# A change to a kernel

A Trainium2 kernel in raw Bass. Each change is traced through the code before it is run; then its result is given, and at the end why.

## The inputs

From the reference program:

~~~python
kernel_name = 'mk_vit_tower_cls_d1_tok_img512_r4_8c1fb7'
~~~

The reference program's inputs, by name, type and shape:

~~~text
x: float32 [32, 1, 128, 128]
cls_tok: float32 [1, 1, 128]
L0_tok_W1_w: float32 [128, 256]
L0_tok_W1_b: float32 [128]
L0_tok_W1_sw: float32 [128, 256]
L0_tok_W1_sb: float32 [128]
L0_tok_W2_w: float32 [128, 256]
L0_tok_W2_b: float32 [128]
L0_tok_W2_sw: float32 [128, 256]
L0_tok_W2_sb: float32 [128]
L0_tok_W3_w: float32 [128, 128]
L0_tok_W3_b: float32 [128]
L0_tok_eps_in1: float32 [256]
L0_tok_eps_out1: float32 [128]
L0_tok_eps_in2: float32 [256]
L0_tok_eps_out2: float32 [128]
L0_attn_Wq: float32 [128, 128]
L0_attn_bq: float32 [128]
L0_attn_Wk: float32 [128, 128]
L0_attn_bk: float32 [128]
L0_attn_Wv: float32 [128, 128]
L0_attn_bv: float32 [128]
L0_attn_Wo: float32 [128, 128]
L0_attn_bo: float32 [128]
L0_attn_rel_k: float32 [137, 16]
L0_attn_rel_v: float32 [137, 16]
L0_ffn_Wr: float32 [8, 128]
L0_ffn_br: float32 [8]
L0_ffn_W1: float32 [8, 128, 256]
L0_ffn_b1: float32 [8, 256]
L0_ffn_W2: float32 [8, 256, 128]
L0_ffn_b2: float32 [8, 128]
~~~

## The kernel

This version passes the check below. Parts that the changes do not touch are left out, as marked.

~~~python
from contextlib import ExitStack
import numpy as np
import concourse.bass as bass
from concourse import mybir
ALU = mybir.AluOpType
ACT = mybir.ActivationFunctionType
AX_X = mybir.AxisListType.X
F32 = mybir.dt.float32
F32R = mybir.dt.float32r
P = 128
IMG = 32
NPATCH = 64
PAIRS = IMG // 2
TOK = IMG * NPATCH
C = 128
PIX = 256
H, HD = 8, 16
PJ = H // 2
QC = NPATCH + 1
E = 8
FH = 256
BLK = 512
NBLK = TOK // BLK
TPB = BLK // P
MAX_REL = 68
SCALE = 1.0 / float(np.sqrt(C))
# ... lines 27 to 36 stand in the diff
M_ALL = 331
IN_BANKS = (6, 7, 0, 1)
Y_BANKS = (3, 5, 4, 5)
OP_BANKS = (5, 6, 2, 3)
CLS = 128 + M_ALL
def constants():
    p = np.arange(P)[:, None]
# ... lines 44 to 49 left out
    pe = np.stack([np.sin(ang), np.cos(ang)], axis=-1).reshape(NPATCH, C)
    k[:, K_PE:K_PE + C] = np.concatenate([pe, pe], axis=0)
    k[:, K_E8:K_E8 + P] = p // HD == c % H
    k[:, K_VM:K_VM + P] = p % 2 == (c // HD) % 2
    k[:, K_E8T:K_E8T + P] = p % H == c // HD
    k[:, K_PM:K_PM + PJ] = p // 32 == np.arange(PJ)
    k[:, K_HP:K_HP + 2] = (p // HD) % 2 == np.arange(2)
# ... lines 57 to 62 stand in the diff
               Wr, br, fW1, fb1, fW2, fb2, out):
    with ExitStack() as ctx:
        def sb(name, cols, parts=P):
            return ctx.enter_context(nc.sbuf_tensor(name, [parts, cols], F32))
        def sem(name):
            return ctx.enter_context(nc.semaphore(name))
# ... lines 69 to 92 stand in the diff
        xi = region_e
# ... lines 94 to 107 stand in the diff
        misc = sb("misc", M_ALL)
        W3T = misc[:, M_W3:M_W3 + C]
        WrT = misc[:, M_WR:M_WR + E]
# ... lines 111 to 127 left out
        b2s = sb("b2s", C)
# ... lines 129 to 147 left out
        top = sb("top", 2 * H)
        ntop = sb("ntop", 2 * H)
        esum = sb("esum", 2 * H)
# ... lines 151 to 175 stand in the diff
        rstd_ok xn_ok xnT_ps xnT_ok xnTd_ok q_ps k_ps v_ps QT_ok KT_ok QP_ok KM_ok VBD_ok cls_ps clsv_ok a2_ps
# ... lines 177 to 183 stand in the diff
            n = [0]
            def link(ins):
                n[0] += 1
                ins.then_inc(S[name], 1)
# ... lines 188 to 202 stand in the diff
        @block.sync
        def _(sp_):
            xv = x.rearrange("(s b) o (i r) w -> s (b o i) (r w)", s=2, i=8)
            for half in range(2):
                sp_.dma_start(xraw[:, 0, half * 1024:(half + 1) * 1024],
                              xv[0, :, half * 1024:(half + 1) * 1024]).then_inc(S[f"d_x{half}"], 16)
            for r, b in ((V_EO1, eps_out1), (V_EO2, eps_out2), (V_B1, W1_b), (V_SB1, W1_sb), (V_B2, W2_b),
                         (V_SB2, W2_sb)):
                sp_.dma_start(rows[r:r + 1, :], b.unsqueeze(0)).then_inc(S["d_rows"], 16)
            for i, w in enumerate((W2_w, W2_sw)):
                sp_.dma_start(wprep[:, 2 + i, :], w).then_inc(S["d_w2"], 16)
            sp_.dma_start(xraw[:, 1, :], xv[1]).then_inc(S["d_x2"], 16)
            for i, w in enumerate((Wq, Wk, Wv, Wo)):
                sp_.dma_start(wqkvo[:, i * C:(i + 1) * C], w).then_inc(S["d_attn"], 16)
            for par in range(2):
                src = bass.AP(tensor=rel_v.tensor, offset=rel_v.offset + 5 * HD, ap=[[HD, NPATCH], [1, QC * HD]])
                sp_.dma_start(region_d[par:P:2, 3072:3072 + QC * HD], src).then_inc(S["d_rvd"], 16)
# ... lines 220 to 240 stand in the diff
            g.dma_start(clsr[0:IMG, :], cls_tok.rearrange("a b c -> (a b) c").to_broadcast([IMG, C]))\
                .then_inc(S["d_cls"], 16)
            g.dma_start(w3[:, :], W3_w).then_inc(S["d_w3"], 16)
            g.dma_start(rel_rows[:, 0:C].rearrange("p (h d) -> p h d", h=H),
                        relk8[4:132].to_broadcast([P, H, HD])).then_inc(S["d_rel"], 16)
            g.dma_start(rel_rows[0:1, C:2 * C].rearrange("p (h d) -> p h d", h=H),
                        relk8[132:133].to_broadcast([1, H, HD])).then_inc(S["d_rel"], 16)
            g.dma_start(rel_rows[0:65, 2 * C:3 * C].rearrange("p (h d) -> p h d", h=H),
                        relv8[4:69].to_broadcast([65, H, HD])).then_inc(S["d_rel"], 16)
            g.dma_start(wr[0:E, :], Wr).then_inc(S["d_rel"], 16)
# ... lines 251 to 257 stand in the diff
            bb = [P, BLK // NPATCH, NPATCH]
            def gated(n):
                pool.wait_ge(S["tanh_ok"], n + 1)
                b = slice(n * BLK, (n + 1) * BLK)
                g.tensor_tensor(gate[:, b], gate[:, b], sp[:, b], ALU.mult).then_inc(S["m_ok"], 1)
# ... lines 263 to 266 left out
            def masked_queries(n):
                b = slice(n * BLK, (n + 1) * BLK)
                pool.wait_ge(S["QT_ok"], n + 1)
                g.tensor_tensor(QPf[:, 0, b], QT[:, b], kc[:, K_PM:K_PM + 1].to_broadcast([P, BLK]), ALU.mult)\
                    .then_inc(S["QP0_ok"], 1)
            def class_key(n):
# ... lines 273 to 275 left out
                g.tensor_tensor(tc_[:, b].rearrange("p (b q) -> p b q", q=NPATCH),
                                QT[:, b].rearrange("p (b q) -> p b q", q=NPATCH),
                                kcq[:, :].unsqueeze(1).to_broadcast(bb), ALU.mult).then_inc(S["tc_ok"], 1)
# ... lines 279 to 294 left out
            for n in range(NBLK):
                b = slice(n * BLK, (n + 1) * BLK)
                pool.wait_ge(S["KM_ok"], n + 1)
# ... lines 298 to 304 stand in the diff
            ins.then_inc(S["h0o_ok"], 1)
            for p in range(PAIRS):
                pool.wait_ge(S["r_ok"], p + 1)
                e_, r_ = SP[p % 4], rsum[:, 8 * (p % 2):8 * (p % 2) + 8]
                js = PJ if p < PAIRS - 1 else PJ // 2
                ev = e_[:, 0:P * js].rearrange("p (j k s) -> p j k s", j=js, s=2)
                rv = r_[:, 0:2 * js].rearrange("p (j s) -> p j s", j=js).unsqueeze(2).to_broadcast([P, js, NPATCH, 2])
# ... lines 312 to 318 stand in the diff
                pool.wait_ge(S["x2T_ok"], n + 1)
                g.tensor_tensor(x_lo[:, b], xn2T[:, b], x_hi[:, b].bitcast(F32), ALU.subtract).then_inc(S["xlo_ok"], 1)
            def deviation2(n):
                m, w = (P, TPB) if n < NBLK else (IMG, 1)
# ... lines 323 to 327 left out
            deviation2(2)
            low(0)
# ... lines 330 to 335 stand in the diff
            link = chain(act, "act_c")
            a.dma_start(kc[:, :], consts).then_inc(S["d_const"], 16)
            for i, v in enumerate((eps_in1, eps_in2)):
                a.dma_start(ei[:, i * PIX:(i + 1) * PIX], v.unsqueeze(0).to_broadcast([P, PIX]))\
# ... lines 340 to 355 left out
            def tanh(n):
                b = slice(n * BLK, (n + 1) * BLK)
                a.activation(sp[:, b], sp[:, b], ACT.Tanh).then_inc(S["tanh_ok"], 1)
            def root_sign(i):
                b = slice(i * PIX, (i + 1) * PIX)
                link(a.activation(ei_root[:, b], ei[:, b], ACT.Abs))
                a.activation(ei_root[:, b], ei_root[:, b], ACT.Sqrt).then_inc(S["ei_act"], 1)
                a.activation(ei_sign[:, b], ei[:, b], ACT.Sign).then_inc(S["ei_act"], 1)
            a.preload_act_table_set("sqrt_and_others")
            for i, w in enumerate((W1_w, W1_sw)):
                a.dma_start(wprep[:, i, :], w).then_inc(S["d_w0"], 16)
# ... lines 367 to 376 left out
            a.activation(wnT[:, 0:256], bank[3][:, 0:256], ACT.Copy).then_inc(S["wnT_okA"], 1)
# ... lines 378 to 386 left out
            a.activation(misc[:, :], bank[2][:, 128:128 + M_ALL], ACT.Copy).then_inc(S["misc_ok"], 1)
# ... lines 388 to 393 left out
            def evac_xn(n):
                b = slice(n * BLK, (n + 1) * BLK)
                act.wait_ge(S["xnT_ps"], n + 1)
                a.activation(xnT[:, b], bank[2 + n % 2][:, :], ACT.Copy).then_inc(S["xnT_ok"], 1)
                a.activation(xnTd[:, b, :], bank[2 + n % 2][:, :].unsqueeze(2).to_broadcast([P, BLK, 2]),
                             ACT.Copy).then_inc(S["xnTd_ok"], 1)
# ... lines 400 to 424 left out
            for i in range(8):
# ... lines 426 to 429 left out
                if i % 2 == 1:
# ... lines 431 to 433 left out
                    a.activation(KT[:, b], KT[:, b], ACT.Copy, scale=clsv[:, 0:1]).then_inc(S["uc_ok"], 1)
            for i in range(1, PAIRS + 1):
# ... lines 436 to 448 left out
                for h in range(H):
# ... lines 450 to 452 left out
                last = a.activation(SP[p % 4][:, 512:520], SP[p % 4][:, 512:520], ACT.Exp)
                last.then_inc(S["e_ok"], 1)
# ... lines 455 to 460 stand in the diff
                a.activation(LR[:, n * BLK:n * BLK + m], bank[5 + n % 2][0:E, 0:m], ACT.Copy).then_inc(S["lr_ok"], 1)
            def evac_x2(n):
                m = BLK if n < NBLK else IMG
                act.wait_ge(S["x2T_ps"], n + 1)
# ... lines 465 to 477 stand in the diff
            for n in range(5):
                evac_x2(n)
                if n:
# ... lines 481 to 483 left out
                    gelu(2 * n - 2)
                    gelu(2 * n - 1)
# ... lines 486 to 500 stand in the diff
            link = chain(dve, "dve_c")
            def mark(ins):
                marks[0] += 1
                ins.then_inc(S["dve_m"], 1)
                return marks[0]
            def after(n):
                dve.wait_ge(S["dve_m"], n)
# ... lines 508 to 519 left out
            def clamp(n):
                b = slice(n * BLK, (n + 1) * BLK)
                dve.wait_ge(S["g_ps"], n + 1)
                v.tensor_scalar(sp[:, b], bank[4 + n % 2][:, :], nb[:, 0:1], 30.0, ALU.add, ALU.min).then_inc(S["tmin_ok"], 1)
# ... lines 524 to 532 left out
            for w in range(2):
# ... lines 534 to 541 left out
                v.tensor_tensor(wn[:, w, :], wn[:, w, :], wprep[:, 2 * w, :], ALU.add).then_inc(S["wn_ok"], 1)
            link(v.tensor_tensor(nb[:, 2:4], vecs[:, V_SB1:V_SB2 + 1:3], eo[:, 6:8], ALU.mult))
            v.tensor_tensor(nb[:, 0:2], nb[:, 2:4], vecs[:, V_B1:V_B2 + 1:3], ALU.add).then_inc(S["nb_ok"], 1)
# ... lines 545 to 549 left out
            v.tensor_scalar(clsn[0:1, 1:2], mv[0:1, 1:2], EPS, None, ALU.add).then_inc(S["ve_c"], 1)
# ... lines 551 to 556 left out
            v.tensor_scalar(clsn[0:1, :], clsr[0:1, :], mv[0:1, 0:1], sml[0:1, 0:1], ALU.subtract, ALU.mult)\
# ... lines 558 to 560 left out
            dve.wait_ge(S["d_rvd"], 32)
            for s in range(2):
# ... lines 563 to 569 stand in the diff
                dve.wait_ge(S["in_ps"], n + 1)
                dve.wait_ge(S["m_ok"], n + 1)
                v.scalar_tensor_tensor(xi[:, b], bank[IN_BANKS[n]][:, :], nb[:, 1:2], gate[:, b], op0=ALU.add,
                                       op1=ALU.mult).then_inc(S["xi_ok"], 1)
            def embed(n):
                b = slice(n * BLK, (n + 1) * BLK)
# ... lines 576 to 582 left out
            def moments(src, n, w, m, done):
# ... lines 584 to 589 left out
                v.tensor_scalar(ve[0:m, n * TPB:n * TPB + w],
                                mv[0:m, 2 * n * TPB:2 * (n * TPB + w)].rearrange("p (t s) -> p t s", s=2)[:, :, 1],
                                EPS, None, ALU.add).then_inc(S[done], 1)
# ... lines 593 to 618 left out
            for s in range(2):
                v.tensor_scalar(RKB[:, :, s], relkT, kc[:, K_HP + s:K_HP + s + 1], None, ALU.mult)\
                    .then_inc(S["relkb_ok"], 1)
# ... lines 622 to 626 left out
            v.tensor_tensor(clsv[:, 5:6], clsv[:, 2:3], relvT[:, 64:65], ALU.add).then_inc(S["clsv_ok"], 1)
# ... lines 628 to 645 left out
            def red(g):
                dve.wait_ge(S["tcT_ps"], g + 1)
                dst = (Sc if g < 4 else Sct)[:, (g % 4) * 32:(g % 4) * 32 + 32]
                v.tensor_reduce(dst, bank[4 + g % 4][:, :].rearrange("p (m d) -> p m d", d=HD), axis=AX_X,
                                op=ALU.add).then_inc(S["tc_red"], 1)
# ... lines 651 to 659 left out
            def add(p):
# ... lines 661 to 700 left out
            def probs(p):
                dve.wait_ge(S["pt_ps"], p + 1)
                v.tensor_copy(PT[:, :, 2 * p:2 * p + 2, 0:NPATCH],
                              bank[4 + p % 2][:, :].rearrange("p (j b q) -> p j b q", j=PJ, b=2)).then_inc(S["pt_ok"], 1)
            cv = cx[:, :].rearrange("p (b k) -> p b k", b=2)
            m2, c00, r2 = sml[:, 2:4], sml[:, 4:5], sml[:, 6:8]
            def class_scores():
# ... lines 708 to 713 left out
                v.tensor_scalar(cv[:, :, NPATCH], m2, -1.0, c00, ALU.mult, ALU.add).then_inc(S["cx_ok"], 1)
# ... lines 715 to 752 left out
            def class_key(n):
# ... lines 754 to 763 left out
                v.tensor_tensor(OT[:, b], OT[:, b], tmpx[:, :], ALU.add).then_inc(S["pc_m"], 1)
            for p in range(PAIRS + 6):
                softmax(p if p < PAIRS else None, p - 2 if 0 <= p - 2 < PAIRS else None,
                        p + 1 if p + 1 < PAIRS else None)
                if p == PAIRS + 1:
# ... lines 769 to 773 left out
                    v.tensor_tensor(ev, ev, rv, ALU.mult).then_inc(S["half_ok"], 1)
# ... lines 775 to 800 left out
            dve.wait_ge(S["pc_m"], NBLK)
            ov = OT[:, :].rearrange("p (b q) -> p b q", q=NPATCH)
            for n in range(4):
                dve.wait_ge(S["w2_ps"], n + 1)
                o = ov[:, :, 16 * n:16 * n + 16]
                v.scalar_tensor_tensor(o, bank[4 + n][:, :].rearrange("p (q b) -> p b q", q=16),
                                       vecs[:, V_BV:V_BV + 1], o, op0=ALU.add, op1=ALU.add).then_inc(S["o_ok"], 1)
            dve.wait_ge(S["w2_ps"], 5)
            link(v.scalar_tensor_tensor(OTc[:, :], bank[0][:, 0:IMG], vecs[:, V_BV:V_BV + 1], OTc[:, :],
                                        op0=ALU.add, op1=ALU.add))
            v.scalar_tensor_tensor(OTc[:, :], bank[0][:, IMG:2 * IMG], clsv[:, 5:6], OTc[:, :], op0=ALU.mult,
# ... lines 812 to 817 stand in the diff
                        dve.wait_ge(S["h0o_ok"], 1)
                        dve.wait_ge(S["op_ps"], n + 1)
                        b = slice(n * BLK, (n + 1) * BLK)
                        v.tensor_tensor(KT[:, b], bank[OP_BANKS[n]][:, :], h0[:, b], ALU.add)\
                            .then_inc(S["h1_ok"], 1)
                        dve.wait_ge(S["h1_ok"], n + 1)
                    else:
                        dve.wait_ge(S["h1a_ok"], n - 1)
# ... lines 826 to 840 left out
            for n in (2, 3, 4):
                b = slice(n * BLK, n * BLK + (BLK if n < NBLK else IMG))
                dve.wait_ge(S["xhi_ok"], n + 1)
                dve.wait_ge(S["x2T_ok"], n + 1)
                v.tensor_tensor(x_lo[:, b], xn2T[:, b], x_hi[:, b].bitcast(F32), ALU.subtract).then_inc(S["xloD_ok"], 1)
            lv = lg[:, :].rearrange("p (t e) -> p t e", e=E)
            full = [P, NT, E]
            ra, rb, rc, rd = (rt[:, i * NT * E:(i + 1) * NT * E].rearrange("p (t e) -> p t e", e=E) for i in range(4))
            cb = comb[:, :].rearrange("p (t e) -> p t e", e=E)
# ... lines 850 to 859 left out
            v.tensor_tensor(lv, lv, over(m1), ALU.subtract).then_inc(S["lg_ok"], 1)
            dve.wait_ge(S["lexp_ok"], 1)
# ... lines 862 to 869 left out
            link(v.scalar_tensor_tensor(rc, rb, -2.0, ra, op0=ALU.mult, op1=ALU.add))
            link(v.tensor_reduce(m1, rc, axis=AX_X, op=ALU.max))
            link(v.tensor_tensor(rc, rc, over(m1), ALU.is_equal))
            link(v.tensor_tensor(rc, rc, prio, ALU.mult))
# ... lines 874 to 899 stand in the diff
            def mm(o, l, r, start=True, stop=True):
                return t_.matmul(o, l, r, start=start, stop=stop)
# ... lines 902 to 931 left out
            t_.transpose(bank[2][:, 0:NVEC], rows[0:NVEC, :], ident[0:NVEC, 0:NVEC]).then_inc(S["vec_ps"], 1)
# ... lines 933 to 960 left out
            t_.transpose(o[:, M_XC:M_XC + 1], clsn[0:1, :], ident[0:1, 0:1]).then_inc(S["misc_ps"], 1)
# ... lines 962 to 986 left out
            def queries_keys(n):
# ... lines 988 to 991 left out
                mm(bank[6][:, :], wq, xnT[:, b]).then_inc(S["q_ps"], 1)
                if n:
                    pe.wait_ge(S["KT_ok"], n)
                mm(bank[7][:, :], wk, xnT[:, b]).then_inc(S["k_ps"], 1)
# ... lines 996 to 1011 left out
            mm(bank[2][:, CLS + 2:CLS + 3], wv, xcT).then_inc(S["cls_ps"], 1)
# ... lines 1013 to 1042 left out
            pe.wait_ge(S["QP0_ok"], 4)
            pe.wait_ge(S["xnTd_ok"], 4)
            pe.wait_ge(S["relkb_ok"], 2)
# ... lines 1046 to 1118 left out
            for p in range(PAIRS + 5):
# ... lines 1120 to 1126 left out
                if p == 2:
                    pe.wait_ge(S["tc_red"], 8)
                    t_.transpose(bank[7][:, 0:P], Sct[:, :], ident)
                    mm(bank[7][:, P:P + 1], kc[:, K_E8:K_E8 + P], clsv[:, 4:5]).then_inc(S["c0_ps"], 1)
# ... lines 1131 to 1166 left out
            pe.wait_ge(S["h0o_ok"], 1)
# ... lines 1168 to 1173 left out
            mm(bank[4][0:IMG, 128:256], OTc[:, :], wo).then_inc(S["opc_ps"], 1)
# ... lines 1175 to 1177 left out
            def turn2(n):
                pe.wait_ge(S["xn2_ok"], n + 1)
                if n:
                    pe.wait_ge(S["x2T_ok"], n)
# ... lines 1182 to 1185 left out
            def up(e, blk):
                for s in range(2):
                    i = 10 * e + 2 * blk + s
                    if h_before(i) > 0:
                        pe.wait_ge(S["gelu_ok"], h_before(i))
                    w = slice(e * FH + s * P, e * FH + (s + 1) * P)
                    t = slice(blk * FB, (blk + 1) * FB)
                    o = bank[h_bank(i)][:, 0:FB]
                    mm(o, w1_hi[:, w], x_hi[:, t], True, False)
                    mm(o, w1_lo[:, w], x_hi[:, t], False, False)
                    mm(o, w1_hi[:, w], x_lo[:, t], False, True).then_inc(S["h_ps"], 1)
            def router(n):
                m = BLK if n < NBLK else IMG
                pe.wait_ge(S["x2T_ok"], n + 1)
# ... lines 1200 to 1202 left out
                mm(bank[5 + n % 2][0:E, 0:m], WrT, xn2T[:, n * BLK:n * BLK + m]).then_inc(S["lr_ps"], 1)
            def turn_logits(n):
# ... lines 1205 to 1207 left out
                for t in range(4 * n, 4 * n + TPB if n < NBLK else NT):
                    m = P if t < PAIRS else IMG
                    last = t_.transpose(bank[4][0:m, 256 + t * E:256 + (t + 1) * E], LR[:, t * P:t * P + m],
                                        ident[0:E, 0:E])
                last.then_inc(S["lg_ps"], 1)
# ... lines 1213 to 1219 stand in the diff
                if n == 4:
                    router(4)
                pe.wait_ge(S["xlo_ok" if n < 3 else "xloD_ok"], n if n < 3 else n - 2)
                up(0, n - 1)
                turn_logits(n - 1)
            turn_logits(4)
            pe.wait_ge(S["xloD_ok"], 3)
# ... lines 1227 to 1281 stand in the diff
        'Wq', 'bq', 'Wk', 'bk', 'Wv', 'bv', 'Wo', 'bo', 'rel_k', 'rel_v')] + ['L0_ffn_' + n for n in (
            'Wr', 'br', 'W1', 'b1', 'W2', 'b2')]
# ... lines 1284 to 1298 left out
~~~

## The check

Each version is built for the chip and then run in the instruction-level simulator with its race detector on. The run must end, and the outputs must be finite and agree with the reference within bounds. A version can fail by a data race, a semaphore race, a deadlock, NaN or inf, wrong values, a read of memory that it has not written, or a refusal by the build. The simulator fills memory that was never written with NaN and refuses most reads of bytes that still belong to an earlier tile.

## Change 1, to the kernel above

~~~diff
--- before.py
+++ after.py
@@ -27,10 +27,17 @@
 EPS = 1e-5
 ALL = TOK + IMG
 NT = PAIRS + 1
-FB = ALL // 5
+NB = 5
+FB = ALL // NB
+UNITS = E * NB
+PRE = 2 * NB
+RING = 12
+ACC_BANKS = (1, 4, 5, 6, 7)
+DONE = (0, 3, 6, 9, 13, 16)
 K_ID, K_PE, K_E8, K_VM, K_E8T = 0, 128, 256, 384, 512
 K_PM, K_HP, K_KP, K_PR, K_PRIO = 640, 644, 646, 648, 664
-K_ALL = 672
+K_SEL, K_LOW = 672, 680
+K_ALL = 681
 V_B1, V_SB1, V_EO1, V_B2, V_SB2, V_EO2, V_BQ, V_BK, V_BV, V_FB1 = 0, 1, 2, 3, 4, 5, 6, 7, 8, 9
 NVEC = V_FB1 + E * FH // P
 M_W3, M_WR, M_RK, M_RV, M_XC = 0, 128, 136, 265, 330
@@ -57,6 +64,8 @@
     k[:, K_KP:K_KP + 2] = p % 2 == np.arange(2)
     k[:, K_PR:K_PR + PAIRS] = p // H == np.arange(PAIRS)
     k[:, K_PRIO:K_PRIO + E] = E - np.arange(E)[None, :]
+    k[:, K_SEL:K_SEL + E] = (p == np.arange(E)) | (p == 2 * E + np.arange(E))
+    k[:, K_LOW:K_LOW + 1] = -((p >= E) & (p < 2 * E)).astype(np.float32)
     return k
 def vit_kernel(nc, consts, x, cls_tok, W1_w, W1_b, W1_sw, W1_sb, W2_w, W2_b, W2_sw, W2_sb, W3_w, W3_b,
                eps_in1, eps_out1, eps_in2, eps_out2, Wq, bq, Wk, bk, Wv, bv, Wo, bo, rel_k, rel_v,
@@ -69,24 +78,14 @@
         bank = [ctx.enter_context(nc.psum_tensor(f"bank{i}", [P, 512], F32)) for i in range(8)]
         kc = sb("kc", K_ALL)
         ident = kc[:, K_ID:K_ID + P]
-        region_c = sb("region_c", PJ * IMG * QC)
-        PT = region_c[:, :].rearrange("p (j b q) -> p j b q", j=PJ, b=IMG)
-        xnTd = region_c[:, 0:2 * TOK].rearrange("p (t s) -> p t s", s=2)
-        gate = region_c[:, 2 * TOK:3 * TOK]
-        sp = region_c[:, 3 * TOK:4 * TOK]
-        region_d = sb("region_d", 2 * 2 * ALL)
-        QP = region_d[:, 0:PJ * TOK].rearrange("p (j b q) -> p j b q", j=PJ, b=IMG)
-        QPf = region_d[:, 0:PJ * TOK].rearrange("p (j t) -> p j t", j=PJ)
-        HB = region_d[:, :].rearrange("p (u s t) -> p u s t", u=2, s=2)
-        pc_rep = region_d[:, 0:TOK].rearrange("p (r h d) -> p r h d", r=PAIRS, h=H)
-        wprep = region_d[:, 0:1024].rearrange("p (w i) -> p w i", w=4)
-        ei = region_d[:, 1024:1536]
-        ei_root = region_d[:, 1536:2048]
-        ei_sign = region_d[:, 2048:2560]
-        wn = region_d[:, 2560:3072].rearrange("p (w i) -> p w i", w=2)
-        rvd = region_d[:, 3072:3072 + QC * HD].rearrange("p (q d) -> p q d", q=QC)
+        early = ExitStack()
+        def sbe(name, cols):
+            return early.enter_context(nc.sbuf_tensor(name, [P, cols], F32))
+        def sbr(name, cols):
+            return ctx.enter_context(nc.sbuf_tensor(name, [P, cols], F32R))
         QT = sb("QT", ALL)
         xn2T = QT
+        yT = QT
         KT = sb("KT", NT * P)
         acc = KT[:, :].rearrange("p (t c) -> p t c", t=NT)
         region_e = sb("region_e", 4 * 520)
@@ -94,14 +93,7 @@
         tc_ = region_e
         LR = region_e[0:E, 0:ALL]
         SP = [region_e[:, 520 * i:520 * i + 520] for i in range(4)]
-        h0 = sb("h0", TOK)
-        xnT = sb("xnT", TOK)
-        OT = xnT
         OTc = sb("OTc", IMG)
-        vbd = sb("vbd", IMG * C)
-        VBD = vbd[:, :].rearrange("p (b c) -> p b c", b=IMG)
-        RVBD = sb("RVBD", QC * 32)
-        RV = RVBD[:, :].rearrange("p (q s d) -> p q s d", q=QC, s=2)
         stb = sb("stb", 1024)
         ST = [stb[:, 0:512], stb[:, 512:1024]]
         tmpx = sb("tmpx", 512)
@@ -151,25 +143,59 @@
         rsum = sb("rsum", 2 * H)
         nSc = sb("nSc", PAIRS * H)
         PcA = sb("PcA", PAIRS * H)
+        region_a = sbe("region_a", 8192)
+        xraw = region_a[:, 0:4096].rearrange("p (s n) -> p s n", s=2)
+        xperm = region_a[:, 4096:8192]
+        A2 = region_a[:, :].rearrange("p (j b q) -> p j b q", j=PJ, b=IMG)
+        region_b = sbe("region_b", 4096)
+        xT = region_b[:, :].rearrange("p (r t) -> p r t", r=2)
+        KM = region_b[:, :].rearrange("p (t s) -> p t s", s=2)
+        region_c = sbe("region_c", PJ * IMG * QC)
+        PT = region_c[:, :].rearrange("p (j b q) -> p j b q", j=PJ, b=IMG)
+        xnTd = region_c[:, 0:2 * TOK].rearrange("p (t s) -> p t s", s=2)
+        gate = region_c[:, 2 * TOK:3 * TOK]
+        sp = region_c[:, 3 * TOK:4 * TOK]
+        region_d = sbe("region_d", 2 * 2 * ALL)
+        QP = region_d[:, 0:PJ * TOK].rearrange("p (j b q) -> p j b q", j=PJ, b=IMG)
+        QPf = region_d[:, 0:PJ * TOK].rearrange("p (j t) -> p j t", j=PJ)
+        pc_rep = region_d[:, 0:TOK].rearrange("p (r h d) -> p r h d", r=PAIRS, h=H)
+        wprep = region_d[:, 0:1024].rearrange("p (w i) -> p w i", w=4)
+        ei = region_d[:, 1024:1536]
+        ei_root = region_d[:, 1536:2048]
+        ei_sign = region_d[:, 2048:2560]
+        wn = region_d[:, 2560:3072].rearrange("p (w i) -> p w i", w=2)
+        rvd = region_d[:, 3072:3072 + QC * HD].rearrange("p (q d) -> p q d", q=QC)
+        vbd = sbe("vbd", IMG * C)
+        VBD = vbd[:, :].rearrange("p (b c) -> p b c", b=IMG)
+        RVBD = sbe("RVBD", QC * 32)
+        RV = RVBD[:, :].rearrange("p (q s d) -> p q s d", q=QC, s=2)
+        h0 = sbe("h0", TOK)
+        xnT = sbe("xnT", TOK)
+        OT = xnT
+        early.close()
+        w1_sb = sb("w1_sb", E * FH)
+        w2_all = sb("w2_all", E * 2 * C)
+        w1_hi, w1_lo = sbr("w1_hi", E * FH), sbr("w1_lo", E * FH)
+        w2h, w2l = sbr("w2h", E * 2 * C), sbr("w2l", E * 2 * C)
+        w2_hi, w2_lo = (w[:, :].rearrange("p (e s d) -> p e s d", e=E, s=2) for w in (w2h, w2l))
+        x_hi, x_lo = sbr("x_hi", ALL), sbr("x_lo", ALL)
+        HI = [sbr(f"HI{i}", 2 * FB) for i in range(3)]
+        LO = [sbr(f"LO{i}", 2 * FB) for i in range(2)]
+        g_all = sb("g_all", RING * 2 * FB)
+        G = g_all[:, :].rearrange("p (u s t) -> p u s t", u=RING, s=2)
+        GC = [sb(f"GC{i}", 2 * FB) for i in range(2)]
+        combS = sbr("combS", ALL)
+        sel_all = sbr("sel_all", E * P)
+        SEL = sel_all[:, :].rearrange("p (e m) -> p e m", e=E)
+        chi = sbr("chi", NT * E)
+        comb3 = sb("comb3", NT * 3 * E)
+        C3 = comb3[:, :].rearrange("p (t r e) -> p t r e", t=NT, r=3)
+        b2h = sbr("b2h", C)
+        b2st = sbr("b2st", C)
         lg = sb("lg", NT * E)
         rt = sb("rt", 4 * NT * E)
         rs_ = sb("rs_", 2 * NT)
         comb = sb("comb", NT * E)
-        combT = vbd
-        early = ExitStack()
-        region_a = early.enter_context(nc.sbuf_tensor("region_a", [P, 8192], F32))
-        xraw = region_a[:, 0:4096].rearrange("p (s n) -> p s n", s=2)
-        xperm = region_a[:, 4096:8192]
-        A2 = region_a[:, :].rearrange("p (j b q) -> p j b q", j=PJ, b=IMG)
-        region_b = early.enter_context(nc.sbuf_tensor("region_b", [P, 4096], F32))
-        xT = region_b[:, :].rearrange("p (r t) -> p r t", r=2)
-        KM = region_b[:, :].rearrange("p (t s) -> p t s", s=2)
-        early.close()
-        w1_sb = sb("w1_sb", E * FH)
-        w2_all = sb("w2_all", E * 2 * C)
-        w2_sb = w2_all[:, :].rearrange("p (e s d) -> p e s d", e=E, s=2)
-        w1_hi, w1_lo, x_hi, x_lo = (ctx.enter_context(nc.sbuf_tensor(n, [P, w], F32R)) for n, w in (
-            ("w1_hi", E * FH), ("w1_lo", E * FH), ("x_hi", ALL), ("x_lo", ALL)))
         names = """d_const d_rows d_bias d_w1 d_w2 d_x0 d_x1 d_x2 d_small d_rel d_rvd d_attn d_ffn d_fw1 d_out w1hi_ok w1_split
         xlo_ok xloD_ok xhi_ok vec_ps vecs_ok eo_act ei_act wn_ok wnT_ps wnT_okA wnT_ok cls_n misc_ps misc_ok nb_ok d_w0
         d_cls d_w3 xperm_ok xT_ps xT_evA xT_evD g_ps gate_ok tmin_ok tanh_ok m_ok in_ps xi_ok y_ps h0_ok ve_ok
@@ -177,7 +203,8 @@
         a2_evA a2_evD kcq_ok tc_ok ua_ok uc_ok tcT_ps tc_red c0_ps cx_ok cexp_ok p0d_ok p0T_ps ptc_ok pc_m ve_c
         rstd_c s1_ps st_ok s_ps top_ok dc_ok e_ok r_ok half_ok pn_ok pc_ok pt_ps pt_ok w1_ps w1_ev rep_ok pcT_ps pcx_ok
         w2_ps o_ok oc_ok op_ps opc_ps h1_ok h1a_ok h1c_ok ve2_ok rstd2_ok xn2_ok x2T_ps x2T_ok lr_ps lr_ok lg_ps
-        lg_ok lexp_ok comb_ok cT_ps cT_ok base_ps acc_ok h_ps gelu_ok y2_ps h0o_ok relkb_ok QP0_ok dve_c dve_m act_c
+        lg_ok lexp_ok comb_ok cS_ps cSA_ok cSD_ok cz_ok sel_ok b2_ok base_ps bc_ps gc_ok hi_ok lo_ok dn_ps yT_ok tr_ps
+        out_ok w2hi_ok w2_split b2z h_ps gelu_ok h0o_ok relkb_ok QP0_ok dve_c dve_m act_c
         pool_c""".split()
         S = {n: sem(n) for n in names}
         def chain(eng, name):
@@ -188,15 +215,13 @@
                 eng.wait_ge(S[name], n[0])
             return link
         def h_bank(i):
-            return i % 4 if i < 12 else 5 + i - 12 if i < 14 else (i - 2) % 4
+            return i % 4 if i < 12 else 5 + i - 12 if i < 14 else (i - 2) % 4 if i < 2 * PRE else 2 + i % 2
         def h_before(i):
-            return i - 3 if i < 12 else 0 if i < 14 else i - 5 if i < 18 else i - 3
-        def out_base(g):
-            return 2 * g
-        def out_expert(e, g):
-            return 2 * g + 1 if e == 0 else 5 + 5 * e + g
-        def out_bank(u):
-            return 4 + (u + 1) % 4
+            return i - 3 if i < 12 else 0 if i < 14 else i - 5 if i < 18 else i - 3 if i < 2 * PRE + 2 else i - 1
+        def pair(t):
+            return t[:, :].rearrange("p (s t) -> p s t", s=2)
+        def block_of(b):
+            return slice(b * FB, (b + 1) * FB)
         block = ctx.enter_context(nc.Block())
         relk8 = rel_k.unsqueeze(1)
         relv8 = rel_v.unsqueeze(1)
@@ -220,21 +245,23 @@
             sp_.wait_ge(S["st_ok"], PAIRS)
             sp_.dma_start(w1_sb[:, :].rearrange("p (e h) -> p e h", e=E), fW1.rearrange("e d h -> d e h"))\
                 .then_inc(S["d_fw1"], 16)
-            sp_.dma_start(w2_sb, fW2.rearrange("e (s h) d -> h e s d", s=2)).then_inc(S["d_ffn"], 16)
+            sp_.dma_start(w2_all[:, :].rearrange("p (e s d) -> p e s d", e=E, s=2),
+                          fW2.rearrange("e (s h) d -> h e s d", s=2)).then_inc(S["d_ffn"], 16)
             ov = out.rearrange("(r b) t c -> b t r c", b=2)
-            for g in range(5):
-                sp_.wait_ge(S["acc_ok"], 5 + 5 * (E - 1) + g + 1)
-                if g < 4:
-                    for b2 in range(2):
-                        sp_.dma_start(ov[b2, 1:QC, 4 * g:4 * g + 4, :],
-                                      acc[64 * b2:64 * b2 + 64, 4 * g:4 * g + 4, :]).then_inc(S["d_out"], 16)
-                else:
-                    sp_.dma_start(out[:, 0, :], acc[0:IMG, PAIRS, :]).then_inc(S["d_out"], 16)
-            sp_.wait_ge(S["d_out"], 16 * 9)
+            for b in range(NB):
+                t0, t1 = DONE[b], DONE[b + 1]
+                sp_.wait_ge(S["out_ok"], b + 1)
+                for b2 in range(2):
+                    sp_.dma_start(ov[b2, 1:QC, t0:t1, :],
+                                  acc[64 * b2:64 * b2 + 64, t0:t1, :]).then_inc(S["d_out"], 16)
+            sp_.wait_ge(S["out_ok"], NB + 1)
+            sp_.dma_start(out[:, 0, :], acc[0:IMG, PAIRS, :]).then_inc(S["d_out"], 16)
+            sp_.wait_ge(S["d_out"], 16 * (2 * NB + 1))
         @block.gpsimd
         def _(pool):
             g = nc.gpsimd
             link = chain(pool, "pool_c")
+            g.memset(b2s[:, :], 0.0).then_inc(S["b2z"], 1)
             g.dma_start(rows[V_FB1:NVEC, :], fb1.rearrange("e (s h) -> (e s) h", s=2)).then_inc(S["d_bias"], 16)
             for r, b in ((V_BQ, bq), (V_BK, bk), (V_BV, bv)):
                 g.dma_start(rows[r:r + 1, :], b.unsqueeze(0)).then_inc(S["d_bias"], 16)
@@ -251,7 +278,9 @@
             g.dma_start(posb[:, :], W3_b.unsqueeze(0).to_broadcast([P, C])).then_inc(S["d_small"], 16)
             g.dma_start(bob[:, :], bo.unsqueeze(0).to_broadcast([P, C])).then_inc(S["d_small"], 16)
             g.dma_start(brb[:, :], br.unsqueeze(0).to_broadcast([P, E])).then_inc(S["d_small"], 16)
-            g.dma_start(b2s[0:E, :], fb2).then_inc(S["d_small"], 16)
+            pool.wait_ge(S["b2z"], 1)
+            for r in range(3):
+                g.dma_start(b2s[r * E:(r + 1) * E, :], fb2).then_inc(S["d_small"], 16)
             link(g.memset(mhalf[:, :], -0.5))
             pool.wait_ge(S["ve_c"], 1)
             g.tensor_tensor(clsn[0:1, 2:3], clsn[0:1, 1:2], mhalf[0:1, 0:1], ALU.pow).then_inc(S["rstd_c"], 1)
@@ -298,7 +327,7 @@
                 kt = KT[:, b].rearrange("p (b q) -> p b q", q=NPATCH)
                 g.tensor_tensor(kt, kt, relkT[:, 65:129].unsqueeze(1).to_broadcast(bb), ALU.add)\
                     .then_inc(S["ua_ok"], 1)
-            pool.wait_ge(S["d_small"], 64)
+            pool.wait_ge(S["d_small"], 96)
             for n in range(NBLK):
                 hv = h0[:, n * BLK:(n + 1) * BLK].rearrange("p (t c) -> p t c", c=C)
                 ins = g.tensor_tensor(hv, hv, bob[:, :].unsqueeze(1).to_broadcast([P, TPB, C]), ALU.add)
@@ -312,7 +341,10 @@
                 g.tensor_tensor(ev, ev, rv, ALU.mult).then_inc(S["pn_ok"], 1)
                 g.tensor_tensor(PcA[:, p * H:(p + 1) * H], e_[:, 512:520], r_, ALU.mult).then_inc(S["pc_ok"], 1)
             pool.wait_ge(S["w1hi_ok"], 1)
-            g.tensor_tensor(w1_lo[:, :], w1_sb[:, :], w1_hi[:, :].bitcast(F32), ALU.subtract).then_inc(S["w1_split"], 1)
+            for i in range(4):
+                c = slice(i * 512, (i + 1) * 512)
+                g.tensor_tensor(w1_lo[:, c], w1_sb[:, c], w1_hi[:, c].bitcast(F32), ALU.subtract)\
+                    .then_inc(S["w1_split"], 1)
             def low(n):
                 b = slice(n * BLK, n * BLK + (BLK if n < NBLK else IMG))
                 pool.wait_ge(S["xhi_ok"], n + 1)
@@ -330,6 +362,12 @@
             deviation2(3)
             low(1)
             deviation2(4)
+            g.memset(combS[:, :].bitcast(F32), 0.0).then_inc(S["cz_ok"], 1)
+            pool.wait_ge(S["w2hi_ok"], 1)
+            for i in range(4):
+                c = slice(i * 512, (i + 1) * 512)
+                g.tensor_tensor(w2l[:, c], w2_all[:, c], w2h[:, c].bitcast(F32), ALU.subtract)\
+                    .then_inc(S["w2_split"], 1)
         @block.scalar
         def _(act):
             a = nc.scalar
@@ -455,6 +493,8 @@
             a.preload_act_table_set("gelu_and_others")
             act.wait_ge(S["d_fw1"], 16)
             a.activation(w1_hi[:, :], w1_sb[:, :], ACT.Copy).then_inc(S["w1hi_ok"], 1)
+            act.wait_ge(S["d_ffn"], 16)
+            a.activation(w2h[:, :], w2_all[:, :], ACT.Copy).then_inc(S["w2hi_ok"], 1)
             def evac_logits(n):
                 m = BLK if n < NBLK else IMG
                 act.wait_ge(S["lr_ps"], n + 1)
@@ -465,13 +505,23 @@
                 a.activation(x_hi[:, n * BLK:n * BLK + m], bank[7][:, 0:m], ACT.Copy).then_inc(S["xhi_ok"], 1)
                 a.activation(xn2T[:, n * BLK:n * BLK + m], bank[7][:, 0:m], ACT.Copy).then_inc(S["x2T_ok"], 1)
             def gelu(i):
-                e, s, blk = i // 10, i % 2, (i // 2) % 5
+                u, k = i // 2, i % 2
                 act.wait_ge(S["h_ps"], i + 1)
-                if e >= 2 and i % 10 == 0:
-                    act.wait_ge(S["y2_ps"], 5 * (e - 1))
-                v = V_FB1 + 2 * e + s
-                a.activation(HB[:, e % 2, s, blk * FB:(blk + 1) * FB], bank[h_bank(i)][:, 0:FB], ACT.Gelu,
+                if u >= RING:
+                    act.wait_ge(S["gc_ok"], u - RING + 1)
+                v = V_FB1 + 2 * (u // NB) + k
+                a.activation(G[:, u % RING, k, :], bank[h_bank(i)][:, 0:FB], ACT.Gelu,
                              bias=vecs[:, v:v + 1]).then_inc(S["gelu_ok"], 1)
+            def high(i):
+                act.wait_ge(S["gc_ok"], i + 1)
+                if i >= 3:
+                    act.wait_ge(S["dn_ps"], i - 2)
+                a.activation(HI[i % 3][:, :], GC[i % 2][:, :], ACT.Copy).then_inc(S["hi_ok"], 1)
+            def evac_comb(g):
+                act.wait_ge(S["cS_ps"], g + 1)
+                act.wait_ge(S["cz_ok"], 1)
+                a.activation(combS[0:3 * E, g * BLK:(g + 1) * BLK], bank[4 + g][0:3 * E, :], ACT.Copy)\
+                    .then_inc(S["cSA_ok"], 1)
             for n in (2, 3):
                 act.wait_ge(S["op_ps"], n + 1)
                 a.activation(KT[:, n * BLK:(n + 1) * BLK], bank[OP_BANKS[n]][:, :], ACT.Copy).then_inc(S["h1a_ok"], 1)
@@ -486,15 +536,27 @@
             act.wait_ge(S["lg_ok"], 1)
             a.activation(lg[:, :], lg[:, :], ACT.Exp).then_inc(S["lexp_ok"], 1)
             a.preload_act_table_set("gelu_and_others")
-            for i in range(8, 20):
+            for i in range(8, 2 * PRE):
                 gelu(i)
-            for n in range(5):
-                m = BLK if n < NBLK else IMG
-                act.wait_ge(S["cT_ps"], n + 1)
-                a.activation(combT[0:E, n * BLK:n * BLK + m], bank[4 + n % 4][0:E, 0:m], ACT.Copy)\
-                    .then_inc(S["cT_ok"], 1)
-            for i in range(20, 10 * E):
+            evac_comb(1)
+            evac_comb(3)
+            for i in range(2 * PRE, 2 * RING):
+                if i == 2 * PRE + 2:
+                    high(0)
                 gelu(i)
+            high(1)
+            fed = RING
+            for i in range(UNITS):
+                if i + 2 < UNITS:
+                    high(i + 2)
+                if i % 4 != 3 and fed < UNITS:
+                    gelu(2 * fed)
+                    gelu(2 * fed + 1)
+                    fed += 1
+                if i >= UNITS - NB:
+                    b = i - (UNITS - NB)
+                    act.wait_ge(S["dn_ps"], i + 1)
+                    a.activation(yT[:, block_of(b)], bank[ACC_BANKS[b]][:, 0:FB], ACT.Copy).then_inc(S["yT_ok"], 1)
         @block.vector
         def _(dve):
             v = nc.vector
@@ -563,7 +625,7 @@
                 v.tensor_scalar(RV[:, :, s, :], rvd, kc[:, K_KP + s:K_KP + s + 1], None, ALU.mult)
                 if s == 0:
                     clamp(2)
-            dve.wait_ge(S["d_small"], 64)
+            dve.wait_ge(S["d_small"], 96)
             link(v.tensor_tensor(posb[:, :], posb[:, :], kc[:, K_PE:K_PE + C], ALU.add))
             def inner(n):
                 b = slice(n * BLK, (n + 1) * BLK)
@@ -812,6 +874,10 @@
                                    op1=ALU.add).then_inc(S["oc_ok"], 1)
             link(v.tensor_tensor(clsr[0:IMG, :], clsr[0:IMG, :], bob[0:IMG, :], ALU.add))
             link(v.memset(lg[:, PAIRS * E:NT * E], 0.0))
+            v.tensor_copy(SEL, kc[:, K_SEL:K_SEL + E].unsqueeze(2).to_broadcast([P, E, P])).then_inc(S["sel_ok"], 1)
+            link(v.tensor_copy(b2h[:, :], b2s[:, :]))
+            v.scalar_tensor_tensor(b2st[:, :], b2h[:, :].bitcast(F32), kc[:, K_LOW:K_LOW + 1], b2s[:, :],
+                                   op0=ALU.mult, op1=ALU.add).then_inc(S["b2_ok"], 1)
             def residual(n):
                 if n < NBLK:
                     if n < 2:
@@ -874,26 +940,51 @@
             link(v.tensor_reduce(m1, rc, axis=AX_X, op=ALU.max))
             link(v.tensor_tensor(rc, rc, over(m1), ALU.is_equal))
             link(v.tensor_tensor(rd, rb, rc, ALU.add))
-            v.tensor_tensor(cb, ra, rd, ALU.mult).then_inc(S["comb_ok"], 1)
-            def base(g):
-                dve.wait_ge(S["base_ps"], g + 1)
-                m, w = (P, BLK) if g < NBLK else (IMG, C)
-                a_ = KT[0:m, g * BLK:g * BLK + w]
-                v.tensor_tensor(a_, bank[out_bank(out_base(g))][0:m, 0:w], a_, ALU.add).then_inc(S["acc_ok"], 1)
-            for e in range(E):
-                for g in range(5):
-                    if e == 0:
-                        base(g)
-                    u = out_expert(e, g)
-                    dve.wait_ge(S["y2_ps"], 5 * e + g + 1)
-                    dve.wait_ge(S["acc_ok"], u if e == 0 else u - 4)
-                    for i in range(4 if g < 4 else 1):
-                        t = 4 * g + i
-                        m = P if t < PAIRS else IMG
-                        last = v.scalar_tensor_tensor(acc[0:m, t, :], bank[out_bank(u)][0:m, i * C:(i + 1) * C],
-                                                      comb[0:m, t * E + e:t * E + e + 1], acc[0:m, t, :],
-                                                      op0=ALU.mult, op1=ALU.add)
-                    last.then_inc(S["acc_ok"], 1)
+            link(v.tensor_tensor(cb, ra, rd, ALU.mult))
+            link(v.tensor_copy(chi[:, :], comb[:, :]))
+            hv = chi[:, :].bitcast(F32).rearrange("p (t e) -> p t e", e=E)
+            v.tensor_copy(C3[:, :, 0:2, :], hv.unsqueeze(2).to_broadcast([P, NT, 2, E]))
+            v.tensor_tensor(C3[:, :, 2, :], cb, hv, ALU.subtract).then_inc(S["comb_ok"], 1)
+            def evac_comb(g):
+                dve.wait_ge(S["cS_ps"], g + 1)
+                if g == 0:
+                    dve.wait_ge(S["cz_ok"], 1)
+                m = BLK if g < NBLK else IMG
+                v.tensor_copy(combS[0:3 * E, g * BLK:g * BLK + m], bank[4 + g if g < NBLK else 1][0:3 * E, 0:m])\
+                    .then_inc(S["cSD_ok"], 1)
+            def weigh(i):
+                dve.wait_ge(S["gelu_ok"], 2 * i + 2)
+                dve.wait_ge(S["bc_ps"], i + 1)
+                v.tensor_tensor(pair(GC[i % 2]), G[:, i % RING, :, :],
+                                bank[0][:, 0:FB].unsqueeze(1).to_broadcast([P, 2, FB]), ALU.mult)\
+                    .then_inc(S["gc_ok"], 1)
+            def low(i):
+                dve.wait_ge(S["hi_ok"], i + 1)
+                dve.wait_ge(S["gc_ok"], i + 1)
+                if i >= 2:
+                    dve.wait_ge(S["dn_ps"], i - 1)
+                v.tensor_tensor(LO[i % 2][:, :], GC[i % 2][:, :], HI[i % 3][:, :].bitcast(F32), ALU.subtract)\
+                    .then_inc(S["lo_ok"], 1)
+            def finish(b):
+                dve.wait_ge(S["tr_ps"], b + 1)
+                w = slice(DONE[b] * C, DONE[b + 1] * C)
+                v.tensor_tensor(KT[:, w], bank[2 + b % 2][:, 0:(DONE[b + 1] - DONE[b]) * C], KT[:, w], ALU.add)\
+                    .then_inc(S["out_ok"], 1)
+                if b == NB - 1:
+                    w = slice(PAIRS * C, NT * C)
+                    v.tensor_tensor(KT[0:IMG, w], bank[2 + b % 2][0:IMG, 3 * C:4 * C], KT[0:IMG, w], ALU.add)\
+                        .then_inc(S["out_ok"], 1)
+            evac_comb(0)
+            evac_comb(2)
+            evac_comb(4)
+            weigh(0)
+            weigh(1)
+            for i in range(UNITS):
+                low(i)
+                if i + 2 < UNITS:
+                    weigh(i + 2)
+            for b in range(NB):
+                finish(b)
         @block.tensor
         def _(pe):
             t_ = nc.tensor
@@ -1213,7 +1304,7 @@
             keep_warm(9)
             turn2(0)
             keep_warm(6, spare=0)
-            pe.wait_ge(S["w1_split"], 1)
+            pe.wait_ge(S["w1_split"], 4)
             for n in range(1, 5):
                 turn2(n)
                 router(n - 1)
@@ -1227,55 +1318,82 @@
             up(0, 4)
             for blk in range(5):
                 up(1, blk)
-            def down(e, g):
-                need = min(5, ((g + 1) * BLK + FB - 1) // FB)
-                pe.wait_ge(S["gelu_ok"], 10 * e + 2 * need)
-                u = out_expert(e, g)
-                if u >= 4:
-                    pe.wait_ge(S["acc_ok"], u - 3)
-                else:
-                    pe.wait_ge(S["cT_ok"], u + 2)
+            def turn_comb(g):
+                pe.wait_ge(S["comb_ok"], 1)
+                if g == 0:
+                    pe.wait_ge(S["x2T_ok"], 5)
+                    pe.wait_ge(S["h1a_ok"], 2)
+                    pe.wait_ge(S["gelu_ok"], 14)
+                if g == 4:
+                    pe.wait_ge(S["gelu_ok"], 2 * PRE)
                 for i in range(4 if g < 4 else 1):
                     t = 4 * g + i
                     m = P if t < PAIRS else IMG
-                    for s in range(2):
-                        last = mm(bank[out_bank(u)][0:m, i * C:(i + 1) * C], HB[:, e % 2, s, t * P:t * P + m],
-                                  w2_sb[:, e, s, :], s == 0, s == 1)
-                last.then_inc(S["y2_ps"], 1)
-            pe.wait_ge(S["d_ffn"], 16)
-            pe.wait_ge(S["gelu_ok"], 14)
-            pe.wait_ge(S["comb_ok"], 1)
-            pe.wait_ge(S["x2T_ok"], 5)
-            pe.wait_ge(S["h1a_ok"], 2)
+                    last = t_.transpose(bank[4 + g if g < NBLK else 1][0:3 * E, i * P:i * P + m],
+                                        comb3[0:m, t * 3 * E:(t + 1) * 3 * E], ident[0:m, 0:m])
+                last.then_inc(S["cS_ps"], 1)
+            def chunks(b):
+                pe.wait_ge(S["cSD_ok"], (1, 1, 2, 2, 3)[b])
+                if b:
+                    pe.wait_ge(S["cSA_ok"], (0, 1, 1, 2, 2)[b])
+            def spread(i):
+                e, b = divmod(i, NB)
+                if i < NB:
+                    chunks(b)
+                if i:
+                    pe.wait_ge(S["gc_ok"], i)
+                else:
+                    pe.wait_ge(S["gelu_ok"], 2 * PRE - 1)
+                    pe.wait_ge(S["sel_ok"], 1)
+                mm(bank[0][:, 0:FB], SEL[:, e, :], combS[:, block_of(b)]).then_inc(S["bc_ps"], 1)
+            def base(b):
+                chunks(b)
+                if b == 0:
+                    pe.wait_ge(S["cSD_ok"], 3)
+                    pe.wait_ge(S["b2_ok"], 1)
+                mm(bank[ACC_BANKS[b]][:, 0:FB], b2st[:, :], combS[:, block_of(b)], True, False)
+            def down(i):
+                e, b = divmod(i, NB)
+                if i == 0:
+                    pe.wait_ge(S["w2_split"], 4)
+                pe.wait_ge(S["lo_ok"], i + 1)
+                o = bank[ACC_BANKS[b]][:, 0:FB]
+                for s in range(2):
+                    hi, lo = (pair(t)[:, s, :] for t in (HI[i % 3], LO[i % 2]))
+                    mm(o, w2_hi[:, e, s, :], hi, False, False)
+                    mm(o, w2_lo[:, e, s, :], hi, False, False)
+                    last = mm(o, w2_hi[:, e, s, :], lo, False, e == E - 1 and s == 1)
+                last.then_inc(S["dn_ps"], 1)
+            def turn_out(b):
+                pe.wait_ge(S["yT_ok"], b + 1)
+                if b < 2:
+                    pe.wait_ge(S["gelu_ok"], 2 * UNITS - 1 + b)
+                else:
+                    pe.wait_ge(S["out_ok"], b - 1)
+                for i, t in enumerate(range(DONE[b], DONE[b + 1])):
+                    last = t_.transpose(bank[2 + b % 2][:, i * C:(i + 1) * C], yT[:, t * P:(t + 1) * P], ident)
+                if b == NB - 1:
+                    last = t_.transpose(bank[2 + b % 2][0:IMG, 3 * C:4 * C], yT[:, TOK:ALL], ident)
+                last.then_inc(S["tr_ps"], 1)
             for g in range(5):
-                if g == 4:
-                    pe.wait_ge(S["cT_ok"], 1)
-                for i in range(4 if g < 4 else 1):
-                    t = 4 * g + i
-                    m = P if t < PAIRS else IMG
-                    last = t_.transpose(bank[4 + g % 4][0:E, i * P:i * P + m], comb[0:m, t * E:(t + 1) * E],
-                                        ident[0:m, 0:m])
-                last.then_inc(S["cT_ps"], 1)
-            pe.wait_ge(S["d_small"], 64)
-            def base(g):
-                u = out_base(g)
-                if u >= 4:
-                    pe.wait_ge(S["acc_ok"], u - 3)
-                else:
-                    pe.wait_ge(S["cT_ok"], u + 2)
-                for i in range(4 if g < 4 else 1):
-                    t = 4 * g + i
-                    m = P if t < PAIRS else IMG
-                    last = mm(bank[out_bank(u)][0:m, i * C:(i + 1) * C], combT[0:E, t * P:t * P + m], b2s[0:E, :])
-                last.then_inc(S["base_ps"], 1)
-            for e in range(E):
-                for g in range(5):
-                    if e == 0:
-                        base(g)
-                    down(e, g)
-                if e + 2 < E:
-                    for blk in range(5):
-                        up(e + 2, blk)
+                turn_comb(g)
+            spread(0)
+            up(*divmod(PRE, NB))
+            for b in range(NB):
+                base(b)
+            spread(1)
+            up(*divmod(PRE + 1, NB))
+            fed = RING
+            for i in range(UNITS):
+                if i + 2 < UNITS:
+                    spread(i + 2)
+                down(i)
+                if i % 4 != 3 and fed < UNITS:
+                    up(*divmod(fed, NB))
+                    fed += 1
+                if i > UNITS - NB:
+                    turn_out(i - (UNITS - NB) - 1)
+            turn_out(NB - 1)
 _NAMES = ['x', 'cls_tok'] + ['L0_tok_' + n for n in (
     'W1_w', 'W1_b', 'W1_sw', 'W1_sb', 'W2_w', 'W2_b', 'W2_sw', 'W2_sb', 'W3_w', 'W3_b', 'eps_in1', 'eps_out1',
     'eps_in2', 'eps_out2')] + ['L0_attn_' + n for n in (
~~~

### Trace

1. Hunks, in order.
   - Constants: `NB`, `UNITS`=40, `PRE`=10, `RING`=12, `ACC_BANKS`, `DONE`. kc grows to 681 columns with K_SEL and K_LOW.
   - Allocation: regions c and d, vbd, RVBD, h0 and xnT join regions a and b in `early`, which is closed. Then w1/w2, hi/lo, HI, LO, g_all, GC, combS, sel_all, chi, comb3, b2h, b2st, lg, rt, rs_ and comb are allocated.
   - Semaphores and `h_bank`/`h_before` change.
   - Sync: output is stored per `DONE` group on out_ok.
   - Pool: b2s memset, three fb2 loads, d_small 96, split w1_lo, combS memset, w2l.
   - ACT: w2h, gelu into the G ring, `high`, `evac_comb`, yT.
   - DVE: SEL, b2h, b2st before `residual`; C3, `weigh`, `low`, `finish`.
   - PE: `turn_comb`, `spread`, `base`, `down`, `turn_out`.

2. d_small count. The printed increments are posb, bob, brb and three b2s loads, so 6*16 = 96. Both waits use 96. The b2s loads cover partitions 0:24, and `pool.wait_ge(S["b2z"], 1)` orders them after the memset. Rows 24:128 stay zero.

3. Constants. K_SEL is 1 at p=e and p=16+e, and K_LOW is -1 on p=8..15. The transposed comb3 holds hi, hi, lo on rows 0:8, 8:16, 16:24. SEL then gives hi+lo. b2st gives b2h-less rows in the middle: b2h*hi + (b2-b2h)*hi + b2h*lo. The algebra is consistent.

4. PSUM banks of the up stage. Unit half i=20 uses bank 2, last used by i=16, and `h_before(20)`=17 waits for gelu 17. i=21 uses bank 3, last used by i=17, with 18 required and given. i=22 uses bank 2 after i=20, with 21 given. `spread(0)` uses bank 0, whose last user is i=18, and it waits for `2 * PRE - 1` = 19. `turn_comb(4)` uses bank 1, last user i=19, and waits for 20. These close.

5. Accumulator banks. `base(0)` starts a group in bank 1 after cSD_ok 3, which is after evac_comb(4) read it. base(1) writes bank 4 after cSD 1; base(2) writes bank 5, read by ACT evac_comb(1), so it needs cSA 1, given; base(3) bank 6 needs cSD 2, given; base(4) bank 7 needs cSA 2, given. One `first_mm` per bank, and the whole region is rewritten, so the accumulation flags hold.

6. Ring progress. ACT `high(0)` comes before gelu(22) and needs gc_ok 1. DVE `weigh(0)` needs gelu 2 and bc_ps 1, which PE issues before up(10). `spread(1)` needs gc_ok 1, and `weigh(1)` needs bc_ps 2; then up(11) needs gelu 22, which precedes `high(0)` (the last are i=20, 21). No cycle. In a middle trip i=4, ACT does high(6), which needs gc 7 and dn_ps 4. PE issues spread(6), then down(4), with down(3) already issued. In the last trip i=39 ACT waits for dn_ps 40 and PE's `down` for lo_ok 40. At `turn_out(0)` gelu 79 is required, and bank 2's last user is i=78. No deadlock appears.

7. Overlay addresses, in columns from the common start after the persistent buffers, taking the allocation as a stack.
   Early: region_a 0-8192, region_b -12288, region_c -20608 (4*32*65=8320), region_d -28928, vbd -33024, RVBD -35104, h0 35104-37152, xnT 37152-39200.
   Late: w1_sb, w2_all, w1_hi, w1_lo end at 8192; w2h, w2l end at 12288; x_hi 14368; x_lo 16448; three HI end at 18944; two LO at 20608; g_all (9984) at 30592; two GC at 32256; combS 34336; sel_all 34336-35360; chi -35496; comb3 -35904; b2h -36032; b2st -36160; lg 36160-36296; rt -36840; rs_ -36874; comb 36880-37016.
   The late total of 37016 is below the early total of 39200, so the peak is the early set. It replaces buffers formerly persistent. The full total cannot be formed from the printed lines.

8. Does any late buffer land on early data still live? xnT/OT starts at 37152, beyond 37016, so it is untouched. w1_sb and w2_all load after st_ok 16. x_hi on region_c and G on region_d are written after the attention output. combS, over vbd and RVBD, is cleared late in Pool's queue, after `low(1)`, which waits for xhi_ok 2.

9. h0 is the next one. sel_all covers h0 columns 0:256. b2h covers h0 columns 800:928, b2st 928:1056, and lg 1056:1192. DVE writes `v.memset(lg[:, PAIRS * E:NT * E], 0.0)` (h0 columns 1184:1192), then `v.tensor_copy(SEL, ...)`, b2h and b2st, all placed before `def residual(n)`. Residual then executes `v.tensor_tensor(KT[:, b], bank[OP_BANKS[n]][:, :], h0[:, b], ALU.add)`. For n=0, b is 0:512, so columns 0:256 (tiles 0 and 1) are read as ones and zeros of SEL. For n=1, columns 800:1024 are read as bias halves. In the passing code lg was persistent and SEL did not exist, so this conflict is new.

10. Is it a race rather than a value fault? The writer and reader are both DVE. The `link` on b2h waits for a completion that comes after SEL in a strict FIFO queue, so SEL is ordered before residual(0). b2st is followed by residual(0), whose h1_ok wait orders it before residual(1). Pool's write of h0 bob precedes its pair loop, and DVE has consumed the probabilities that follow that loop before reaching SEL (those waits are partly left out). DVE has waited for w2_ps 5 before SEL overwrites the RVBD tail, whose PE readers are in left-out lines. The accesses look ordered, and the bytes are simply wrong.

11. Are the values finite? SEL holds 0 and 1, and the b2h/b2st values are finite biases. chi and comb3 are not yet written at residual time, so h0 keeps its data there. The layer norm stays finite. Patch tokens of tiles 0 and 1 lose their residual entirely, and part of tiles 6, 7 and 8 does too. That error is of order one and reaches the output through acc in KT.

12. Weighing. The counts, banks and ring close. The certain fault is the overlay of sel_all, b2h, b2st and lg on h0 before the residual add has read it. A race report on the overlap, or a refusal to read overwritten tensor bytes, is possible but less likely. Forecast: the run ends with finite, wrong outputs.

Verdict before the run: it gives wrong values (chance of passing: 8 in 100).

### Result

The version failed with a data race.

~~~text
RaceCondition: Single-core race (core 0)
WRITE(lg) without proper synchronization with prior op READ(h0) which is PE instruction #817, but this WRITE is only synchronized with PE instructions through #816.
Prior Instruction I-3088 :  PE Matmult wait:S[pcx_ok]>=4 out=[dt.float32@bank2_set:[[512, 128], [1, 512]]] in=[dt.float32@h0_set+1024:[[2048, 128], [1, 512]], dt.float32@kc_set:[[681, 128], [1, 128]]] start_tensor_calc=True stop_tensor_calc=False tile_size=(128, 128) tile_position=(0, 0) 
Current Instruction I-1587 : DVE Memset wait:S[dve_c]>=32 out=[dt.float32@lg_set+128:[[136, 128], [1, 8]]] mode=Const constant=0  update:S[dve_c]++1
~~~

## Trying a fix

Step 9 places `lg` at h0 columns 1056:1192. The DVE memset at `lg_set+128` hits 1184:1192, inside PE #817's read of 1024:1536, and DVE is synchronized only through #816. With `g_all` last, the DVE constants leave h0; `G` reaches it after `lg_ok`.

~~~diff
--- before.py
+++ after.py
@@ -182,6 +182,4 @@
         HI = [sbr(f"HI{i}", 2 * FB) for i in range(3)]
         LO = [sbr(f"LO{i}", 2 * FB) for i in range(2)]
-        g_all = sb("g_all", RING * 2 * FB)
-        G = g_all[:, :].rearrange("p (u s t) -> p u s t", u=RING, s=2)
         GC = [sb(f"GC{i}", 2 * FB) for i in range(2)]
         combS = sbr("combS", ALL)
@@ -197,4 +195,6 @@
         rs_ = sb("rs_", 2 * NT)
         comb = sb("comb", NT * E)
+        g_all = sb("g_all", RING * 2 * FB)
+        G = g_all[:, :].rearrange("p (u s t) -> p u s t", u=RING, s=2)
         names = """d_const d_rows d_bias d_w1 d_w2 d_x0 d_x1 d_x2 d_small d_rel d_rvd d_attn d_ffn d_fw1 d_out w1hi_ok w1_split
         xlo_ok xloD_ok xhi_ok vec_ps vecs_ok eo_act ei_act wn_ok wnT_ps wnT_okA wnT_ok cls_n misc_ps misc_ok nb_ok d_w0
~~~

The totals stay 37016 and 39200. `GC` through `comb` move to 20608-27032 over region_d, whose attention reads likely precede PE #816. `G` takes 27032-37016; only slots 9 to 11 touch h0, and their first writers, gelu(18) onward, follow `lg_ok`. The risks are an unprinted late reader of region_d and a second fault hidden by this race, such as `w2h` over KM. Passing is somewhat more likely than not. Chance of passing: 64 in 100.

The patched version failed with a data race.

~~~text
RaceCondition: Single-core race (core 0)
WRITE(GC0) without proper synchronization with prior op READ(GC0) which is DVE instruction #394, but this WRITE is only synchronized with DVE instructions through #393.
Prior Instruction I-1748 : DVE TensorTensor wait:S[gc_ok]>=1 out=[dt.float32r@LO0_set:[[832, 128], [1, 832]]] in=[dt.float32@GC0_set:[[832, 128], [1, 832]], dt.float32@HI0_set:[[832, 128], [1, 832]]] op=AluOpType.subtract  update:S[lo_ok]++1
Current Instruction I-1751 : DVE TensorTensor wait:S[bc_ps]>=3 out=[dt.float32@GC0_set:[[832, 128], [1, 832]]] in=[dt.float32@g_all_set+1664:[[9984, 128], [1, 832]], dt.float32@bank0_set:[[512, 128], [0, 2], [1, 416]]] op=AluOpType.mult  update:S[gc_ok]++1
~~~

### A second try, on top of the first

The first cause and patch held: the race on `lg` is gone, and one it hid now shows. The prior instruction is `low(0)`, the subtract that reads GC0 and `HI0` and writes `LO0`. The current one is `weigh(2)`: it waits for `bc_ps` 3, reads slot 2 at 2*832=1664 and overwrites `GC[2 % 2]`. `low(0)` stands just before it in DVE's queue, but nothing waits for its completion, so DVE is synchronized only through #393. The change brought this in with two `GC` buffers and no such wait. `weigh(i)` must wait for `low(i - 2)`, which is `lo_ok` at i-1. That wait fits in `weigh`, where every reuse passes. `high(i - 2)` is already covered by `hi_ok`. The reuses of `HI`, `LO` and the `G` slots already wait on `dn_ps` or `gc_ok`.

~~~diff
--- before.py
+++ after.py
@@ -956,4 +956,6 @@
                 dve.wait_ge(S["gelu_ok"], 2 * i + 2)
                 dve.wait_ge(S["bc_ps"], i + 1)
+                if i >= 2:
+                    dve.wait_ge(S["lo_ok"], i - 1)
                 v.tensor_tensor(pair(GC[i % 2]), G[:, i % RING, :, :],
                                 bank[0][:, 0:FB].unsqueeze(1).to_broadcast([P, 2, FB]), ALU.mult)\
~~~

For i from 2 to 39 the wait asks for a count that the earlier `low(i - 2)` supplies, and that instruction stands before it in the same queue, so no cycle can form. The read of GC is then complete before its overwrite. The loop past unit 2 and the output turns have not been reached; their banks and counts recount correctly, but a further hidden race or a value outside the bound is the remaining risk. Chance of passing: 79 in 100.

The patched version passed the check.

The run confirms that nothing else in this check fails, though not on a chip, where the patched version was not run. The move takes the DVE constants off `h0`; `G` slots 9 to 11 still overlay it, but they are first written after `lg_ok`. The second wait orders the reuse of `GC`. "nothing waits for its completion" is false: `down(0)` on PE waits for `lo_ok`, but after `spread(2)`. The first forecast guessed at left-out readers of region_d.

## Why change 1 failed

The deciding rule comes from the message: a write needs synchronization with an earlier read of the same bytes. The PE read serves the residual of block 2, which goes into `OP_BANKS[2]` with a start and no stop; the other operand is columns 0:128 of `kc`, which is `ident`. Before the change `h0` and `lg` had storage of their own, so no wait was needed between them.

The second run shows that the check applies the same rule inside one engine: place in DVE's queue does not count as completion of the earlier read. The kernel before the change had no `GC` buffers to reuse.

A chip would be harmed by the first fault. The Trainium skill's architecture overview says engines run in parallel and order only through semaphores. Besides, `SEL` overwrites `h0` columns 0:256 before DVE's `residual(0)` reads them. For the second fault only the check's report is shown: both instructions stand in DVE's one in-order queue, and no run here shows that a chip would go wrong without the second wait.

The trace in hindsight. Step 10 went wrong. It says "The writer and reader are both DVE" and "The accesses look ordered", having looked only at DVE's `residual` for n = 0 and 1. Blocks 2 and 3 were never followed. ACT evacuates them with `a.activation(KT[:, n * BLK:(n + 1) * BLK], bank[OP_BANKS[n]][:, :], ACT.Copy)`, with no `h0` operand. Their residual must already be in PSUM, which fits the printed `pe.wait_ge(S["h0o_ok"], 1)`. That makes PE a reader of `h0`.

Step 9 found the right overlay, and its offsets recount correctly. Step 11's damage list counts tile 8 without noticing that block 2 goes through PE, and it omits tile 9, where the memset lands. The fault in tiles 0 and 1 is real by the code, but the race stopped the check before it could show. The patched version does not have it: `SEL` and `b2h` no longer lie on `h0`.

Step 6 followed the ring for cycles and counts only. It did not ask which wait covers the read in `low(i)` before `weigh(i + 2)` rewrites the same `GC` buffer, which is the second race. Step 12's "The counts, banks and ring close" therefore does not hold for this reuse.

Step 10 also left the PE readers of `RVBD` under the start of `SEL` open. Step 12 consequently ranked the race too low.

To carry over. When a buffer moves into a region that is freed and reused, list its readers on every engine, including those implied by an evacuation that lacks the operand. For each early write to an overlaying buffer, find the wait that covers each such reader. Do the same for each rotating buffer, even where reader and writer share one engine.
